# A change to a kernel

A Trainium2 kernel in raw Bass. Each change is traced through the code before it is run; then its result is given, and at the end why.

## The inputs

The reference program's inputs, by name, type and shape:

~~~text
L0_attn_a_x: float32 [8, 256, 128]
L0_attn_a_Mq: float32 [128, 512]
L0_attn_a_Mk: float32 [128, 512]
L0_attn_a_Mv: float32 [128, 128]
L0_attn_b_wq: float32 [128, 128]
L0_attn_b_w_down: float32 [128, 64]
L0_attn_b_wk_up: float32 [64, 128]
L0_attn_b_wv_up: float32 [64, 128]
L0_attn_b_wo: float32 [128, 128]
L0_ffn_w_gate: float32 [128, 8]
L0_ffn_b_gate: float32 [8]
L0_ffn_W1: float32 [8, 128, 512]
L0_ffn_b1: float32 [8, 512]
L0_ffn_W2: float32 [8, 512, 128]
L0_ffn_b2: float32 [8, 128]
~~~

## The kernel

This version passes the check below. Parts that the changes do not touch are left out, as marked.

~~~python
from contextlib import ExitStack
import numpy as np
import concourse.bass as bass
from concourse import mybir
ALU = mybir.AluOpType
ACT = mybir.ActivationFunctionType
AX = mybir.AxisListType
F32 = mybir.dt.float32
BF16 = mybir.dt.bfloat16
I32 = mybir.dt.int32
U32 = mybir.dt.uint32
P = 128
D = 128
B = 8
T = 256
NT = B * T // P
# ... lines 17 to 20 left out
RT = T // HA
SCALE_A = 1.0 / 8.0
NE = 8
MLP = 512
MC = MLP // P
# ... lines 26 to 31 stand in the diff
PAGE = 32
NPG = T // PAGE
SCALE_B = float(1.0 / np.sqrt(np.float32(DB)))
MASKED = -1e30
class Chain:
    def __init__(self, eng, sem):
        self.eng, self.sem, self.base, self.k = eng, sem, 0, 0
    def inc(self, ins):
        ins.then_inc(self.sem, 1)
        self.k += 1
    def wait(self):
        self.eng.wait_ge(self.sem, self.base + self.k)
# ... lines 44 to 48 left out
def build(nc, x_in, Mq_in, Mk_in, Mv_in, wq_in, wdown_in, wkup_in, wvup_in, wo_in,
          wg_in, bg_in, W1_in, b1_in, W2_in, b2_in, cst_in, sel_in, out, xs_dram):
    with ExitStack() as ctx:
        def sb(name, shape, dt=F32):
            return ctx.enter_context(nc.sbuf_tensor(name, shape, dt))
# ... lines 54 to 60 stand in the diff
        def const(name):
            a, b = CST[name]
            return cst[:, a:b]
        ident = const("ident")
# ... lines 65 to 71 left out
        xb = sb("xb", [D, 2, T])
# ... lines 73 to 76 left out
        E = sb("E", [P, 4, 2, 2, T])
# ... lines 78 to 88 left out
        zeros = sb("zeros", [P, D])
        lg = sb("lg", [P, 2, NE])
        lmax = sb("lmax", [P, 2])
        lsub = sb("lsub", [P, NT, NE])
        lexp = sb("lexp", [P, NT, NE])
        route_p = sb("route_p", [P, 2, NT])
# ... lines 95 to 99 left out
        above = sb("above", [P, NE, NT])
        tiles = sb("tiles", [P, 4, NE])
        place = sb("place", [P, 2, NE])
        mine = sb("mine", [P, 2, NE])
        pos_f = sb("pos_f", [P, 2])
        pos = sb("pos", [P, NT], U32)
        posb = sb("posb", [P, 2, 2], U32)
        past = sb("past", [P, SLOTS, NE])
        expert_f = sb("expert_f", [P, SLOTS])
        expert = sb("expert", [P, SLOTS], I32)
        skip = sb("skip", [P, NE])
# ... lines 111 to 122 stand in the diff
        wdown = sb("wdown", [D, LAT])
# ... lines 124 to 132 stand in the diff
        Vb = sb("Vb", [P, 2, 2, HB, 32])
        nm = sb("nm", [P, 2, HB])
        nmr = sb("nmr", [P, 2, HB])
        ms = sb("ms", [P, 2, P], BF16)
        mT = sb("mT", [P, 2, P], BF16)
        rsum = sb("rsum", [P, 2, HB])
        OTb = vs[:, :, :, :, :].rearrange("p s h c n -> p (s h c n)").rearrange(
            "p (a q t) -> p a q t", a=2, t=T)
        spare = OT[:, :, :, :, :].rearrange("p h j s i -> p (h j s i)").rearrange("p (k u c) -> p k u c", k=2, u=2)
        att, attT = spare[:, 0, :, :], spare[:, 1, :, :]
        qT = QT[:, :, :, :].rearrange("p a j t -> p (a j t)").bitcast(BF16).rearrange(
            "p (a n t) -> p a n t", a=2, t=T)
        kT = keys[:, :].bitcast(BF16).rearrange("p (a n h t) -> p a n h t", a=2, h=2, t=T)
        Eb = E[:, :, :, :, :].rearrange("p s h c q -> p (s h c q)")[:, 0:2 * 3 * 512].rearrange(
            "p (a k c) -> p a k c", a=2, c=512)
        pb = [ctx.enter_context(nc.psum_tensor(f"bank{i}", [P, 512], F32)) for i in range(4)]
        S4 = ctx.enter_context(nc.psum_tensor("S4", [P, 4, 512], F32))
        S = [S4[:, 0:2, :], S4[:, 2:4, :]]
        loaded = sem("loaded")
        x_loaded = [sem(f"x_loaded{g}") for g in range(4)]
        stored = sem("stored")
        norm = []
        for n in range(4):
            norm.append({k: sem(f"n{n}_{k}") for k in
                         ("stats", "go", "mv", "vareps", "rstd", "xn", "xt", "xnT")})
        a_xb = sem("a_xb")
        a_proj = sem("a_proj")
        a_evd = sem("a_evd")
        a_eva = sem("a_eva")
        a_scores = sem("a_scores")
        a_max = sem("a_max")
        a_exp = sem("a_exp")
        a_rden = sem("a_rden")
        a_vs = sem("a_vs")
        a_av = sem("a_av")
        a_ot = sem("a_ot")
        a_f = sem("a_f")
        a_x = sem("a_x")
        ffn = []
        for n in range(2):
            ffn.append({k: sem(f"f{n}_{k}") for k in
                        ("logits", "chain", "chain1", "chain2", "exp", "counts", "rank", "totals", "pos", "go",
                         "table", "scat0", "scat1",
                         "in0", "in1", "xt", "xgT", "h", "hb", "ht", "hT", "y", "yo",
                         "out0", "out1", "x")})
        gathered = [sem(f"gathered{c}") for c in range(B)]
        bs = {k: sem(f"b_{k}") for k in
              ("const", "chain0", "zero", "xb", "p1", "latT", "turnq", "p2", "turnk", "v", "vb", "chain", "split", "rep", "tq", "qT", "tk",
               "kT", "kTa", "s", "max", "mchain", "ms", "mt", "mT", "st", "exp", "pv", "ot", "on", "rsum", "att",
               "at", "attT", "y", "x")}
        b_loaded = sem("b_loaded")
        sel_loaded = sem("sel_loaded")
# ... lines 185 to 193 stand in the diff
                copies.append((t[:, :, u, :, 48:64], mask))
        copies.append((identb[:, :], ident))
# ... lines 196 to 201 stand in the diff
        def waits(eng, s, value):
            if not isinstance(value, int) or value > 0:
                eng.wait_ge(s, value)
        def live(tile):
            return not isinstance(tile, int) or 0 <= tile < SLOTS
        def there(b):
            return not isinstance(b, int) or 0 <= b < B
        def b_rounds(eng, round_):
# ... lines 210 to 214 left out
            for b in range(5, B + 1):
# ... lines 216 to 219 left out
        def b_parts(eng, chain, p, k):
# ... lines 221 to 225 left out
            if k == 0:
                flat = [turn[:, j, :, :, :].rearrange("p i u c -> p (i u c)") for j in range(2)]
                chain.inc(eng.tensor_tensor(rest[:, :, :, :].rearrange("p i u c -> p (i u c)"), flat[0], flat[1], ALU.add))
            for i in range(2):
                if k == 0:
                    chain.inc(eng.tensor_tensor(part(i, 0), view(turn[:, 0, :, :, :], i), view(turn[:, 1, :, :, :], i),
                                                ALU.add))
                elif k == 1:
                    chain.inc(eng.tensor_tensor(part(i, 1), view(rest, i), part(i, 0), ALU.subtract))
                    chain.inc(eng.tensor_tensor(view(rest2, i), view(rest, i), part(i, 0), ALU.subtract))
                else:
                    chain.inc(eng.tensor_tensor(part(i, 2), view(rest2, i), part(i, 1), ALU.subtract))
            chain.wait()
# ... lines 239 to 253 stand in the diff
        def _(sp):
            for g in range(4):
                sp.dma_start(x[:, 4 * g:4 * g + 4, :], x_view[:, 4 * g:4 * g + 4, :]).then_inc(x_loaded[g], 16)
            sp.dma_start(cst[:, :], cst_in).then_inc(loaded, 16)
# ... lines 258 to 264 stand in the diff
            sp.dma_start(wkv[:, D:2 * D], wvup_in).then_inc(b_loaded, 16)
            sp.dma_start(wo[:, :], wo_in).then_inc(b_loaded, 16)
            sp.dma_start(wg[:, :], wg_in).then_inc(w_loaded, 16)
            sp.dma_start(bg[:, :], bg_in.unsqueeze(0).to_broadcast([P, NE])).then_inc(w_loaded, 16)
            sp.dma_start(W1[:, :, :], W1_in.rearrange("e d m -> d e m")).then_inc(w_loaded, 16)
# ... lines 270 to 278 stand in the diff
                sp.wait_ge(f["scat1"], 16 * NT // 2)
# ... lines 280 to 295 stand in the diff
            sp.wait_ge(stored, 16 * B)
        def evacuate_a(eng, p, i, bank):
            copy = eng.tensor_copy if eng.engine == mybir.EngineType.DVE else eng.copy
            j0 = 4 * bank
# ... lines 300 to 311 left out
        def _(dve):
            def norm_stats(n, c, p):
                s = norm[n]
                for u in range(2):
                    dve.bn_stats(stat[:, p, u, :], x[:, bass.ds(c * 2 + u, 1), :].squeeze(1)).then_inc(s["stats"], 1)
                dve.wait_ge(s["stats"], c * 2 + 2)
                dve.sem_inc(s["go"], 1)
# ... lines 319 to 321 left out
            def norm_apply(n, c, p):
                s = norm[n]
                dve.wait_ge(s["rstd"], c + 1)
                if own(n, c):
                    if n == 1:
                        dve.wait_ge(copied, len(copies))
                elif isinstance(c, int) and c < 2:
                    if n > 0:
                        dve.wait_ge(norm[n - 1]["xt"], B)
                        if n == 2:
                            dve.wait_ge(ffn[0][f"scat{p}"], 16 * (NT // 2 - 2))
                else:
                    dve.wait_ge(s["xt"], c - 1)
                    if n % 2:
                        dve.wait_ge(ffn[n // 2][f"scat{p}"], (c - p) * 16)
# ... lines 337 to 342 stand in the diff
                chain = Chain(dve, f["chain1"])
                chain.restart(c * 7)
                dve.wait_ge(f["logits"], c + 1)
                chain.link(dve.tensor_tensor(lg[:, :, :], bank[:, 0:2 * NE].rearrange("p (t e) -> p t e", e=NE),
                                             bg[:, :].unsqueeze(1).to_broadcast([P, 2, NE]), ALU.add))
                chain.link(dve.tensor_reduce(lmax[:, :], lg[:, :, :], AX.X, ALU.max))
                lmb = lmax[:, :].unsqueeze(2).to_broadcast([P, 2, NE])
                chain.inc(dve.tensor_tensor(lsub[:, bass.ds(c * 2, 2), :], lg[:, :, :], lmb, ALU.subtract))
                chain.link(dve.tensor_tensor(cand[:, :, :], lg[:, :, :], lmb, ALU.is_equal))
                chain.link(dve.tensor_tensor(cand[:, :, :], cand[:, :, :],
                                             const("order").unsqueeze(1).to_broadcast([P, 2, NE]), ALU.mult))
                chain.link(dve.tensor_reduce(cmax[:, :], cand[:, :, :], AX.X, ALU.max))
                chain.link(dve.tensor_tensor(onehot[:, :, :], cand[:, :, :],
                                             cmax[:, :].unsqueeze(2).to_broadcast([P, 2, NE]), ALU.is_equal))
                assert chain.k == 7
                dve.tensor_tensor(pair[:, :], onehot[:, 0, :], onehot[:, 1, :], ALU.add).then_inc(f["counts"], 1)
            def route_places(n, c, p, bank):
                f = ffn[n]
# ... lines 361 to 363 left out
                chain.link(dve.tensor_tensor(place[:, 0, :], bank[:, 2 * NE:3 * NE], const("region"), ALU.add))
                chain.link(dve.tensor_tensor(place[:, 1, :], place[:, 0, :], onehot[:, 0, :], ALU.add))
                chain.link(dve.tensor_tensor(mine[:, :, :], place[:, :, :], onehot[:, :, :], ALU.mult))
                chain.link(dve.tensor_reduce(pos_f[:, :], mine[:, :, :], AX.X, ALU.add))
                last = dve.tensor_copy(pos[:, bass.ds(c * 2, 2)], pos_f[:, :])
                if not own(2 * n + 1, c):
                    last = dve.tensor_copy(posb[:, p, :], pos_f[:, :])
                last.then_inc(f["pos"], 1)
# ... lines 372 to 377 left out
            def a_norm(c):
                if there(c): norm_apply(0, c, c % 2)
                if there(c + 1):
                    dve.wait_ge(x_loaded[(c + 1) // 2], 16)
# ... lines 382 to 387 stand in the diff
            dve.wait_ge(x_loaded[1], 16)
            norm_stats(0, 2, 0)
            norm_apply(0, 1, 1)
            def a_evacuate(b, p, i):
                dve.wait_ge(a_proj, b * 5 + 2 * i + 1)
                evacuate_a(dve, p, i, 0).then_inc(a_evd, 1)
            def a_step(b, hp, p, lag, nxt):
# ... lines 395 to 407 left out
                if isinstance(b, int) and 4 * b + hp + 2 < B:
                    if 4 * b + hp + 3 < B:
# ... lines 410 to 428 left out
            def a_add(b, bank=pb[3]):
                dve.wait_ge(a_f, b + 1)
                xs = x[:, bass.ds(b * 2, 2), :]
# ... lines 432 to 460 left out
            def ffn_table(n):
                f = ffn[n]
# ... lines 463 to 465 left out
                link(dve.tensor_tensor(above[:, :, :], pb[3][:, 3 * NE:4 * NE].unsqueeze(2).to_broadcast([P, NE, NT]),
                                       const("steps").unsqueeze(1).to_broadcast([P, NE, NT]), ALU.is_gt))
                link(dve.tensor_reduce(tiles[:, 0, :], above[:, :, :], AX.X, ALU.add))
                link(dve.tensor_tensor_scan(tiles[:, 1, :], const("ones")[:, 0:NE], tiles[:, 0, :], 0.0,
                                            ALU.mult, ALU.add))
                chain.inc(dve.tensor_tensor(past[:, :, :],
                                            const("slots").unsqueeze(2).to_broadcast([P, SLOTS, NE]),
                                            tiles[:, 1, :].unsqueeze(1).to_broadcast([P, SLOTS, NE]), ALU.is_ge))
                link(dve.tensor_scalar(skip[:, :], tiles[:, 0, :], -float(P), float(REGION), ALU.mult, ALU.add))
                chain.inc(dve.tensor_reduce(expert_f[:, :], past[:, :, :], AX.X, ALU.add))
                link(dve.tensor_tensor(skipped[:, :, 0:NE - 1], past[:, :, 0:NE - 1],
                                       skip[:, 0:NE - 1].unsqueeze(1).to_broadcast([P, SLOTS, NE - 1]), ALU.mult))
                chain.inc(dve.tensor_scalar(expert[:, :], expert_f[:, :], float(NE - 1), None, ALU.min))
                link(dve.tensor_reduce(row_f[:, :], skipped[:, :, 0:NE - 1], AX.X, ALU.add))
                dve.scalar_tensor_tensor(out=row[:, :], in0=const("slots"), scalar=float(P), in1=row_f[:, :],
                                         op0=ALU.mult, op1=ALU.add).then_inc(f["table"], 1)
            def ffn_weights(n):
                f = ffn[n]
                chain = Chain(dve, f["chain"])
                chain.restart(9)
                dve.wait_ge(f["exp"], 2)
                chain.link(dve.tensor_reduce(route_p[:, 1, :], lexp[:, :, :], AX.X, ALU.add))
                chain.link(dve.reciprocal(route_p[:, 0, :], route_p[:, 1, :]))
# ... lines 489 to 500 stand in the diff
                        waits(dve, f["ht"], s - 1)
                        dve.tensor_tensor(hb[:, par, :], S4[:, par, :], b1[:, bass.ds(e, 1), :].squeeze(1), ALU.add
                                          ).then_inc(f["hb"], 1)
                    if live(s - 2):
                        e2 = dve.value_load(expert[0:1, bass.ds(s - 2, 1)], min_val=0, max_val=NE - 1)
                        dve.wait_ge(f["y"], s - 1)
                        if isinstance(s, int):
                            waits(dve, f[f"out{par}"], 16 * ((s - 2) // 2))
                        else:
                            dve.wait_ge(f[f"out{par}"], (s - 2 - par) * 8)
                        dve.tensor_tensor(yo[:, par, :], pb[1 + par][:, 0:D], b2[:, bass.ds(e2, 1), :].squeeze(1),
                                          ALU.add).then_inc(f["yo"], 1)
# ... lines 513 to 521 stand in the diff
            ffn_table(0)
            ffn_weights(0)
            ffn_tiles(0)
            def b_turn(b, i, src, done):
                dve.wait_ge(bs["latT"] if i == 0 else bs["v"], b + 1)
                cos = const("cos").rearrange("p (u d) -> p u d", u=2)
                sin = const("sin").rearrange("p (u r) -> p u r", u=2)
                for u in range(2):
                    v = src(u).rearrange("p (h d) -> p h d", d=DB)
                    o = [turn[:, k, i, u, :].rearrange("p (h d) -> p h d", d=DB) for k in range(2)]
                    c = cos[:, u, :].unsqueeze(1).to_broadcast([P, HB, DB])
                    sn = sin[:, u, 0:DB].unsqueeze(1).to_broadcast([P, HB, DB])
# ... lines 534 to 541 left out
            def b_repeat(b, p):
                dve.wait_ge(bs["split"], b + 1)
                waits(dve, bs["tk"], b * 2 - 2)
                for t, hi, mid in ((qs, (0, 1), (2, 3)), (ks, (0, 2), (1, 3))):
                    v = t[:, p, :, :, :].rearrange("p u h c -> p (u h) c")
                    dst = v[:, :, 8 * hi[1]:8 * hi[1] + 32].rearrange("p n (m d) -> p n m d", d=8)[:, :, 0:4:3, :]
                    dve.tensor_copy(dst, v[:, :, 0:8].unsqueeze(2).to_broadcast([P, 2 * HB, 2, 8]))
                    last = dve.tensor_copy(v[:, :, 8 * mid[1]:8 * mid[1] + 8], v[:, :, 8 * mid[0]:8 * mid[0] + 8])
                last.then_inc(bs["rep"], 1)
            def b_max(b, q):
                if q == 0:
                    waits(dve, bs["ms"], b)
# ... lines 554 to 561 left out
            def b_normal(b, u):
# ... lines 563 to 566 left out
                waits(dve, bs["at"], b)
                dve.tensor_tensor(att[:, u, :].rearrange("p (h d) -> p h d", d=DB), o[:, :, 0:DB],
                                  rsum[:, u, :].unsqueeze(2).to_broadcast([P, HB, DB]), ALU.mult
# ... lines 570 to 578 left out
            def b_round(b, p):
# ... lines 580 to 614 left out
                if l:
                    dve.wait_ge(bs["at"], b)
# ... lines 617 to 640 left out
            for c in range(B + 1):
                if c < B:
                    ffn_add(0, c)
                    dve.wait_ge(ffn[0]["x"], 2 * c + 2)
# ... lines 645 to 654 left out
            dve.sem_inc(bs["split"], 1)
# ... lines 656 to 658 left out
            for h in range(B, B + 2):
                router_first(1, h)
                router_second(1, h)
            dve.wait_ge(ffn[1]["chain1"], 7 * B)
            dve.sem_inc(ffn[1]["exp"], 1)
            ffn_table(1)
            ffn_weights(1)
            ffn_tiles(1)
            for c in range(B):
                ffn_add(1, c)
        @block.scalar
        def _(act):
            def norm_out(n, c, p, bank):
                s = norm[n]
                act.wait_ge(s["xt"], c + 1)
# ... lines 674 to 679 left out
                act.copy(dst, bank[:, 0:T].rearrange("p (t c) -> p t c", t=2)).then_inc(s["xnT"], 1)
# ... lines 681 to 685 left out
            def a_step(b, hp, p, lag, nxt):
# ... lines 687 to 691 left out
                for h in range(2):
                    for c in range(2):
                        k = 2 * h + c
                        last = act.activation(E[:, hp, h, c, :], S[hp % 2][:, h, c * T:(c + 1) * T], ACT.Exp,
# ... lines 696 to 701 left out
                if isinstance(b, int) and 4 * b + hp + 2 < B:
                    norm_out(0, 4 * b + hp + 2, hp % 2, pb[3])
                if isinstance(b, int) and 4 * b + hp < len(copies):
                    if 4 * b + hp == 0:
                        act.wait_ge(loaded, 64)
                        act.wait_ge(sel_loaded, 16)
                    act.copy(*copies[4 * b + hp]).then_inc(copied, 1)
# ... lines 709 to 719 left out
                a_step(7, hp, 1, True, False)
            def ffn_exp(n):
                f = ffn[n]
                act.wait_ge(f["exp"], 1)
# ... lines 724 to 742 stand in the diff
            ffn_tiles(0)
            def b_latent(b):
                act.wait_ge(bs["p1"], b + 1)
                waits(act, bs["p2"], b)
                act.copy(latT[:, :], pb[0][0:LAT, T:2 * T]).then_inc(bs["latT"], 1)
            def b_v(b, p):
                act.wait_ge(bs["p2"], b + 1)
                src = pb[0][:, :].rearrange("p (u i h d) -> p u i h d", u=2, i=2, d=DB)
                waits(act, bs["vb"], b - 1)
# ... lines 752 to 760 left out
            def b_exp(b, q):
                act.wait_ge(bs["st"], b * 4 + q + 1)
                waits(act, bs["pv"], b * 4 + q - 1)
                act.activation(Eb[:, q % 2, :, :], S4[:, 0:3, :], ACT.Exp, scale=SCALE_B).then_inc(bs["exp"], 1)
            def b_outT(b, p, q):
                act.wait_ge(bs["pv"], b * 4 + q + 1)
                act.copy(OTb[:, p, q, :], pb[1][:, 0:T]).then_inc(bs["ot"], 1)
# ... lines 768 to 797 left out
            for c in range(B):
                norm_out(2, c, c % 2, pb[2 + c % 2])
                if c in (0, 2): b_latent(c // 2)
                if c in (1, 4): b_v(c // 3, c // 3)
            b_rounds(act, b_round)
            norm_out(3, B - 1, 1, pb[2])
            ffn_exp(1)
# ... lines 805 to 810 stand in the diff
            pool.memset(sofar[:, :], 0.0).then_inc(pool_const, 1)
            pool.memset(xnT[:, NT:NT + 2, :], 0.0).then_inc(pool_const, 1)
            pool.wait_ge(pool_const, 5)
            def inverse_deviation(n, c, p):
                s = norm[n]
                pool.wait_ge(s["mv"], c + 1)
                pool.tensor_tensor(rstd[:, p, :], mv[:, p, :, 1], consts[:, 0, :], ALU.add).then_inc(s["vareps"], 1)
                pool.wait_ge(s["vareps"], c + 1)
                pool.tensor_tensor(rstd[:, p, :], rstd[:, p, :], consts[:, 1, :], ALU.pow).then_inc(s["rstd"], 1)
            def scatter(n, c, p):
                f = ffn[n]
                pool.wait_ge(f["pos"], c + 1)
# ... lines 823 to 830 stand in the diff
            pool.memset(ms[:, :, :], 0.0).then_inc(bs["const"], 1)
            pool.wait_ge(bs["const"], 2)
            pool.memset(Vb[:, :, :, :, DB:DB + 1], 1.0).then_inc(bs["const"], 1)
            def a_stage(b, p):
                pool.tensor_tensor(xb[:, p, :].rearrange("p (u t) -> p u t", u=2), xnT[:, bass.ds(b * 2, 2), :],
                                   zeros[:, :].unsqueeze(1).to_broadcast([P, 2, P]), ALU.add).then_inc(a_xb, 1)
            def a_values(g, q, p, reuse):
# ... lines 838 to 840 left out
                v = Va[:, p, :, :].unsqueeze(1).to_broadcast([P, 2, 2, HA * VA])
                r = rden[:, q, :].rearrange("p (h c) -> p h c", h=2).unsqueeze(3).to_broadcast([P, 2, 2, HA * VA])
                pool.tensor_tensor(vs[:, q, :, :, :], v, r, ALU.mult).then_inc(a_vs, 1)
            def a_batch(b, p, lag, ahead):
                for hp in range(4):
# ... lines 846 to 852 left out
                    if isinstance(b, int) and 4 * b + hp + 3 < B:
                        inverse_deviation(0, 4 * b + hp + 3, (hp + 3) % 2)
                    a_values(b * 4 + hp, hp, p, lag)
                    if hp == 1 and there(b - 3):
                        scatter(0, b - 3, 1 - p)
                    if hp == 2 and there(b - 1):
# ... lines 859 to 865 stand in the diff
            a_batch(7, 1, True, False)
            scatter(0, 5, 1)
            inverse_deviation(1, 7, 1)
            scatter(0, 6, 0)
            scatter(0, 7, 1)
            pool.wait_ge(a_scores, 4 * B)
# ... lines 872 to 893 stand in the diff
            def b_split(b, p):
                chain = Chain(pool, bs["chain"])
                chain.restart((b - 1) * 9)
                pool.wait_ge(bs["turnq"], b + 1)
# ... lines 898 to 900 left out
                waits(pool, bs["tk"], b * 2 - 2)
# ... lines 902 to 904 left out
                pool.sem_inc(bs["split"], 1)
            def b_maxima(b):
# ... lines 907 to 909 left out
                waits(pool, bs["mt"], b)
                parts = ms[:, :, 0:3 * HB].rearrange("p u (h k) -> p u h k", k=3)
                chain.link(pool.tensor_tensor(
                    parts[:, :, :, 0], nm[:, :, :], zeros[:, 0:2 * HB].rearrange("p (u h) -> p u h", u=2), ALU.add))
# ... lines 914 to 916 left out
                pool.sem_inc(bs["ms"], 1)
            def b_place_v(b, p):
                pool.wait_ge(bs["v"], b + 1)
                waits(pool, bs["pv"], b * 4 - 4)
                z = zeros[:, :].rearrange("p (h d) -> p h d", d=DB)
# ... lines 922 to 925 left out
            def b_round(b, p):
                if isinstance(b, int) and b == 5:
                    for c in range(2):
                        inverse_deviation(3, c, c)
# ... lines 930 to 933 left out
                if isinstance(b, int) and b in (5, 6):
                    inverse_deviation(3, b - 3, (b - 3) % 2)
                if there(b + 4):
                    pool.wait_ge(bs["latT"], b + 3)
                    b_stage(b + 4, p)
# ... lines 939 to 944 stand in the diff
                    scatter(1, 1, 1)
                    inverse_deviation(3, 5, 1)
                    for c in (2, 3):
                        scatter(1, c, c % 2)
                    inverse_deviation(3, 6, 0)
                    scatter(1, 4, 0)
                if isinstance(b, int) and b == 8:
                    inverse_deviation(3, 7, 1)
                    scatter(1, 5, 1)
            pool.wait_ge(norm[2]["xnT"], B)
            pool.wait_ge(bs["latT"], 1)
            b_stage(2, 0)
# ... lines 957 to 965 stand in the diff
                s = norm[n]
                pe.wait_ge(s["xn"], c + 1)
                if n % 2 == 0 and not (n == 0 and c < 2):
                    waits(pe, s["xnT"], c - (0 if n == 0 else 1))
                for u in range(2):
                    last = pe.transpose(bank[:, u * P:(u + 1) * P], normed(n, c, p)[:, u, :], ident)
                last.then_inc(s["xt"], 1)
            def logits(n, c, p, bank):
# ... lines 974 to 976 left out
                last.then_inc(ffn[n]["logits"], 1)
            def ranks(n, c, bank):
                f = ffn[n]
                pe.wait_ge(f["counts"], c + 1)
                waits(pe, f["chain2"], c * 5)
                pe.matmul(bank[:, 2 * NE:3 * NE], const("ones"), sofar[:, :], start=True, stop=False)
                pe.matmul(bank[:, 2 * NE:3 * NE], const("before"), pair[:, :], start=False, stop=True
                          ).then_inc(f["rank"], 1)
            def totals(n):
                f = ffn[n]
                pe.wait_ge(f["chain2"], 5 * B)
                pe.matmul(pb[3][:, 3 * NE:4 * NE], const("ones"), sofar[:, :], start=True, stop=True
                          ).then_inc(f["totals"], 1)
            pe.wait_ge(loaded, 64)
# ... lines 991 to 1036 left out
            def a_step(b, hp, p, lag, nxt):
# ... lines 1038 to 1043 left out
                for c in range(2):
                    for h in range(2):
                        rows = slice(64 * h, 64 * h + 64)
                        last = pe.matmul(S[hp % 2][:, h, c * T:(c + 1) * T],
                                         KH[rows, p, hp, 4 * c:4 * c + 4, :],
                                         QT[rows, p, :, hp * RT:(hp + 1) * RT], start=True, stop=True)
# ... lines 1050 to 1057 left out
                if hp == 2 and lag:
                    if there(b - 3):
                        pe.wait_ge(ffn[0]["pos"], b - 2)
                    if isinstance(b, int) and b == 1:
                        pe.wait_ge(norm[0]["xnT"], B)
# ... lines 1063 to 1067 left out
                if isinstance(b, int) and 4 * b + hp + 2 < B:
                    norm_transpose(0, 4 * b + hp + 2, hp % 2, pb[3])
            pe.wait_ge(pool_const, 5)
# ... lines 1071 to 1091 left out
            pe.wait_ge(ffn[0]["pos"], 6)
# ... lines 1093 to 1096 left out
            pe.wait_ge(ffn[0]["pos"], 7)
            logits(0, 7, 1, pb[3])
            ranks(0, 7, pb[3])
            totals(0)
# ... lines 1101 to 1107 stand in the diff
                    if live(s):
                        e = pe.value_load(expert[0:1, bass.ds(s, 1)], min_val=0, max_val=NE - 1)
                    if live(s + 1):
                        if isinstance(s, int):
                            pe.wait_ge(f[f"in{1 - par}"], 16 * ((s + 1) // 2 + 1))
# ... lines 1113 to 1119 stand in the diff
                        pe.matmul(S4[:, par, :], xgT[:, par, :], W1[:, bass.ds(e, 1), :].squeeze(1), start=True, stop=True
                                  ).then_inc(f["h"], 1)
                    if live(s - 1):
                        pe.wait_ge(f["hb"], s)
                        waits(pe, f["hT"], s - 2)
                        for c in range(MC):
                            last = pe.transpose(S4[:, 3 - par, c * P:(c + 1) * P],
                                                hb[:, 1 - par, c * P:(c + 1) * P], ident)
                        last.then_inc(f["ht"], 1)
                    if live(s - 2):
                        pe.wait_ge(f["hT"], s - 1)
                        waits(pe, f["yo"], s - 3)
                        for c in range(MC):
                            last = pe.matmul(pb[1 + par][:, 0:D], hT[:, par, c, :],
                                             W2[:, bass.ds(e2, 1), c, :].squeeze(1), start=(c == 0), stop=(c == MC - 1))
                        last.then_inc(f["y"], 1)
                    return e, before
                slot_steps(pe, step, SLOTS + 1)
            ffn_tiles(0)
            def b_q(b, p):
# ... lines 1140 to 1145 left out
                pe.matmul(pb[0][0:LAT, T:2 * T], wdown[:, :], xb[:, p, :], start=True, stop=True).then_inc(bs["p1"], 1)
# ... lines 1147 to 1153 left out
            def b_transpose(src, p, i, done):
                dst = pb[0][:, :].bitcast(BF16)
                for n in range(4):
                    for u in range(2):
                        last = pe.transpose(dst[:, n * T + u * P:n * T + (u + 1) * P],
# ... lines 1159 to 1168 left out
            def b_scores(b, p, q):
# ... lines 1170 to 1173 left out
                for d in range(2):
                    n = 2 * q + d
                    waits(pe, bs["max"], before + d)
                    pe.matmul(pb[2 + d][:, :], qT[:, p, n, P:T], kT[:, p, n, :, :], start=True, stop=True
                              ).then_inc(bs["s"], 1)
                waits(pe, bs["max"], before + 2)
                for d in range(2):
                    n = 2 * q + d
                    last = pe.matmul(S4[:, 3, d * T:(d + 1) * T], qT[:, p, n, 0:P], kT[:, p, n, :, 0:P],
# ... lines 1183 to 1187 left out
            def b_scoresT(b, p, q):
                if q == 0:
                    pe.wait_ge(bs["mT"], b + 1)
                waits(pe, bs["exp"], b * 4 + q)
# ... lines 1192 to 1218 left out
            def b_round(b, p):
# ... lines 1220 to 1228 left out
                if l:
                    waits(pe, bs["x"], b - 1)
# ... lines 1231 to 1239 left out
                if n and router_at(b, 0) is not None:
                    pe.wait_ge(norm[3]["xnT"], router_at(b, 0))
                    waits(pe, ffn[1]["pos"], router_at(b, 0) - 1)
# ... lines 1243 to 1247 left out
                if c:
                    waits(pe, bs["att"], b * 2 - 1)
# ... lines 1250 to 1264 left out
                if l:
# ... lines 1266 to 1269 left out
                    last.then_inc(bs["at"], 1)
# ... lines 1271 to 1293 left out
            def router_first(h):
# ... lines 1295 to 1298 left out
                if h == 2:
                    pe.wait_ge(pool_const, 6)
                if there(h - 2):
                    waits(pe, ffn[1]["pos"], h - 2)
                    logits(1, h - 2, h % 2, pb[3])
                if there(h - 1):
                    waits(pe, norm[3]["xnT"], h - 1)
# ... lines 1306 to 1313 left out
            pe.wait_ge(bs["const"], 3)
            pe.wait_ge(copied, len(copies))
            pe.wait_ge(bs["zero"], 1)
            for c in range(B):
# ... lines 1318 to 1327 left out
            for h in range(B, B + 2):
# ... lines 1329 to 1331 left out
            ffn_tiles(1)
def _constants():
    i = np.arange(P)
    cols = {}
    cols["ident"] = np.eye(P)
    cols["pick"] = np.concatenate([np.eye(P) * ((i // VA) % 2 == jj)[:, None] for jj in range(2)], 1)
    inv = 1.0 / 10000.0 ** (np.arange(0, DB, 2, dtype=np.float32) / DB)
    ang = np.outer(np.arange(T, dtype=np.float32), inv)
    cos, sin = np.repeat(np.cos(ang), 2, 1), np.repeat(np.sin(ang), 2, 1)
    sin[:, 0::2] *= -1
    page = np.arange(T)[:, None] // PAGE
    pages = np.arange(NPG)[None, :]
    zero = np.zeros((T, 8))
    qmask = np.concatenate([np.where(page < pages, MASKED, 0.0), zero], 1)
    kmask = np.concatenate([page == pages, zero], 1)
    for name, c in (("cos", cos), ("sin", sin), ("qmask", qmask), ("kmask", kmask)):
        cols[name] = np.concatenate([c[:P], c[P:]], 1)
    cols["order"] = np.tile(NE - np.arange(NE), (P, 1))
# ... lines 1350 to 1355 stand in the diff
def _select():
    s = np.zeros((P, HB, P), np.float32)
    for h in range(HB):
        s[3 * h:3 * h + 3, h, :] = 1.0
    return s.reshape(P, HB * P)
# ... lines 1361 to 1367 left out
def kernel(**inputs):
# ... lines 1369 to 1371 left out
    arrays = {f"in_{n}": np.ascontiguousarray(inputs[n]) for n in _INS}
    arrays["in_constants"] = np.concatenate(list(_constants().values()), 1).astype(np.float32)
    arrays["in_select"] = _select()
    args = [nc.dram_tensor(n, a.shape, mybir.dt.from_np(a.dtype), kind="ExternalInput").ap()
            for n, a in arrays.items()]
    out = nc.dram_tensor("out_0", (B, T, D), F32, kind="ExternalOutput").ap()
    xs = nc.dram_tensor("slots", (ROWS, D), F32).ap()
# ... lines 1379 to 1381 left out
~~~

## The check

Each version is built for the chip and then run in the instruction-level simulator with its race detector on. The run must end, and the outputs must be finite and agree with the reference within bounds. A version can fail by a data race, a semaphore race, a deadlock, NaN or inf, wrong values, a read of memory that it has not written, or a refusal by the build. The simulator fills memory that was never written with NaN and refuses most reads of bytes that still belong to an earlier tile. The race detector takes semaphore waits and drains, with what follows from them, as order. Queue order serves between TensorE's matmuls and transposes, except in the row-tile case below; on another engine it does not order a compute instruction's write after an earlier compute instruction's read, whatever the distance. It also counts as data races, when nothing orders them, two engines on one PSUM bank and 32-partition quadrant, reads included; two matmuls from different row tiles of one tiling mode into one bank and quadrant; and two Pool instructions in which different Q7 cores both read or both write the same 16 partitions, the cores being counted from each operand's start partition. A wait on an engine's compute instruction covers its earlier compute instructions. Most reads of SBUF or PSUM bytes last written under another tensor's name are refused, padding included.

## Change 1, to the kernel above

~~~diff
--- before.py
+++ after.py
@@ -26,6 +26,11 @@
 SLOTS = NT + NE - 1
 REGION = NT * P
 ROWS = NE * REGION + (SLOTS - NT) * P
+W = D + 1
+LAST = SLOTS - NT + 1
+PADS = NE - 1 + LAST
+FILLS = NE - 1 + 3
+TURN = 6
 HB = 16
 DB = D // HB
 LAT = 64
@@ -54,7 +59,7 @@
         def sem(name):
             return ctx.enter_context(nc.semaphore(name))
         x = sb("x", [P, NT, D])
-        xnb = sb("xnb", [P, 2, 2, D])
+        xnb = sb("xnb", [P, 2, 2, W])
         xnT = sb("xnT", [D, NT + 2, P])
         xnTb = sb("xnTb", [D, 2, 2, P])
         cst = sb("cst", [P, NCST])
@@ -111,12 +116,13 @@
         skipped = sb("skipped", [P, SLOTS, NE])
         row_f = sb("row_f", [P, SLOTS])
         row = sb("row", [P, SLOTS], I32)
-        xg = sb("xg", [P, 2, D])
+        xg = sb("xg", [P, 2, W])
+        token = sb("token", [P, TURN, 1], U32)
         xgT = sb("xgT", [D, 2, P])
         hb = sb("hb", [P, 2, MLP])
         hT = sb("hT", [P, 2, MC, P])
         yo = sb("yo", [P, 2, D])
-        yg = sb("yg", [P, NT, D])
+        yg = sb("yg", [P, NT, W])
         sel = sb("sel", [P, HB, P], BF16)
         identb = sb("identb", [P, P], BF16)
         wq = sb("wq", [D, HB * DB])
@@ -124,9 +130,11 @@
         wkv = sb("wkv", [LAT, 2 * D])
         wo = sb("wo", [D, D])
         latT = sb("latT", [LAT, T])
-        turn = sb("turn", [P, 2, 2, 2, D])
-        rest = sb("rest", [P, 2, 2, D])
-        rest2 = sb("rest2", [P, 2, 2, D])
+        ropes = sb("ropes", [P, 16 * D])
+        turn = ropes[:, 0:8 * D].rearrange("p (j i u d) -> p j i u d", j=2, i=2, u=2)
+        rest = ropes[:, 8 * D:12 * D].rearrange("p (i u d) -> p i u d", i=2, u=2)
+        rest2 = ropes[:, 12 * D:16 * D].rearrange("p (i u d) -> p i u d", i=2, u=2)
+        pad = ropes[:, 0:PADS * W].rearrange("p (k w) -> p k w", w=W)
         qs = sb("qs", [P, 2, 2, HB, 64], BF16)
         ks = sb("ks", [P, 2, 2, HB, 64], BF16)
         vst = sb("vst", [P, 2, 2, D])
@@ -185,9 +193,13 @@
         w_loaded = sem("w_loaded")
         pool_const = sem("pool_const")
         copied = sem("copied")
-        slots_zero = sem("slots_zero")
+        slots_zero = [sem(f"slots_zero{n}") for n in range(2)]
+        pads = sem("pads")
+        named = sem("named")
+        rows = [nc.dram_tensor(f"rows{n}", (ROWS, W), F32).ap() for n in range(2)]
+        y_dram = xs_dram
         block = ctx.enter_context(nc.Block())
-        copies = [(sel[:, 4 * k:4 * k + 4, :], yg[:, 4 * k:4 * k + 4, :]) for k in range(4)]
+        copies = [(sel[:, 4 * k:4 * k + 4, :], yg[:, 4 * k:4 * k + 4, 0:D]) for k in range(4)]
         for t, name in ((qs, "qmask"), (ks, "kmask")):
             for u in range(2):
                 mask = const(name)[:, 16 * u:16 * u + 16].unsqueeze(1).unsqueeze(1).to_broadcast([P, 2, HB, 16])
@@ -196,6 +208,10 @@
         def own(n, c):
             return n == 3 or (n == 1 and isinstance(c, int) and c >= B - 2)
         def normed(n, c, p):
+            if own(n, c):
+                return yg[:, 2 * c:2 * c + 2, 0:D]
+            return xnb[:, p, :, 0:D]
+        def rows_of(n, c, p):
             if own(n, c):
                 return yg[:, 2 * c:2 * c + 2, :]
             return xnb[:, p, :, :]
@@ -239,15 +255,15 @@
         def slot_steps(eng, step, last):
             held = None
             for s in range(-1, 3):
-                held = step(s, s % 2, held)
-            each = 6
+                held = step(s, s % TURN, held)
+            each = TURN
             with eng.Fori(0, (SLOTS - 5) // each) as k:
                 held = None
                 for i in range(each):
-                    held = step(k * each + (3 + i), (3 + i) % 2, held)
+                    held = step(k * each + (3 + i), (3 + i) % TURN, held)
             held = None
             for s in range(SLOTS - 2, last + 1):
-                held = step(s, s % 2, held)
+                held = step(s, s % TURN, held)
         x_view = x_in.rearrange("b (u p) d -> p (b u) d", p=P)
         out_view = out.rearrange("b (u p) d -> p (b u) d", p=P)
         @block.sync
@@ -258,7 +274,7 @@
             sp.dma_start(Mq[:, :], Mq_in).then_inc(loaded, 16)
             sp.dma_start(Mk[:, :], Mk_in).then_inc(loaded, 16)
             sp.dma_start(Mv[:, :], Mv_in).then_inc(loaded, 16)
-            sp.dma_start(yg[:, :, :], sel_in.rearrange("p (h k) -> p h k", h=HB)).then_inc(sel_loaded, 16)
+            sp.dma_start(yg[:, :, 0:D], sel_in.rearrange("p (h k) -> p h k", h=HB)).then_inc(sel_loaded, 16)
             sp.dma_start(wq[:, :], wq_in).then_inc(b_loaded, 16)
             sp.dma_start(wdown[:, :], wdown_in).then_inc(b_loaded, 16)
             sp.dma_start(wkv[:, 0:D], wkup_in).then_inc(b_loaded, 16)
@@ -270,9 +286,15 @@
             sp.dma_start(W2[:, :, :, :], W2_in.rearrange("e (c p) d -> p e c d", p=P)).then_inc(w_loaded, 16)
             sp.dma_start(b1[:, :, :], b1_in.unsqueeze(0).to_broadcast([P, NE, MLP])).then_inc(w_loaded, 16)
             sp.dma_start(b2[:, :, :], b2_in.unsqueeze(0).to_broadcast([P, NE, D])).then_inc(w_loaded, 16)
-            sp.wait_ge(pool_const, 1)
-            sp.dma_start(xs_dram.rearrange("(s p) d -> p s d", p=P),
-                         zeros[:, :].unsqueeze(1).to_broadcast([P, ROWS // P, D])).then_inc(slots_zero, 16)
+            sp.wait_ge(pads, 2)
+            for n in range(2):
+                tiles_of = rows[n].rearrange("(s p) w -> p s w", p=P)
+                for e in range(NE - 1):
+                    sp.dma_start(tiles_of[:, e * NT:(e + 1) * NT, :],
+                                 pad[:, e, :].unsqueeze(1).to_broadcast([P, NT, W])).then_inc(slots_zero[n], 16)
+                for k in range((NE - 1) * NT, ROWS // P, LAST):
+                    size = min(LAST, ROWS // P - k)
+                    sp.dma_start(tiles_of[:, k:k + size, :], pad[:, NE - 1:NE - 1 + size, :]).then_inc(slots_zero[n], 16)
             def ffn_loads(n):
                 f = ffn[n]
                 sp.wait_ge(f["scat0"], 16 * NT // 2)
@@ -280,16 +302,25 @@
                 sp.wait_ge(f["table"], 1)
                 def load(s, par):
                     at = sp.value_load(row[0:1, bass.ds(s, 1)], min_val=0, max_val=ROWS - P)
-                    waits(sp, f["xt"], s - 1)
-                    sp.dma_start(xg[:, par, :], xs_dram[bass.ds(at, P), :]).then_inc(f[f"in{par}"], 16)
+                    waits(sp, f["xgT"], s - 1)
+                    sp.dma_start(xg[:, par, :], rows[n][bass.ds(at, P), :]).then_inc(f[f"in{par}"], 16)
                 load(0, 0)
                 load(1, 1)
                 with sp.Fori(1, SLOTS // 2) as k:
                     load(k * 2, 0)
                     load(k * 2 + 1, 1)
                 load(SLOTS - 1, 0)
-            ffn_loads(0)
-            ffn_loads(1)
+            def ffn_return(n):
+                f = ffn[n]
+                sp.wait_ge(f["out0"], 16 * ((SLOTS + 1) // 2))
+                sp.wait_ge(f["out1"], 16 * (SLOTS // 2))
+                for c in range(B):
+                    sp.dma_start(yg[:, 2 * c:2 * c + 2, 0:D],
+                                 y_dram[c * T:(c + 1) * T, :].rearrange("(u p) d -> p u d", p=P)
+                                 ).then_inc(gathered[c], 16)
+            for n in range(2):
+                ffn_loads(n)
+                ffn_return(n)
             for c in range(B):
                 sp.wait_ge(ffn[1]["x"], 2 * c + 2)
                 sp.dma_start(out_view[:, 2 * c:2 * c + 2, :], x[:, 2 * c:2 * c + 2, :]).then_inc(stored, 16)
@@ -337,6 +368,9 @@
                 for u in range(2):
                     last = dve.tensor_scalar(normed(n, c, p)[:, u, :], x[:, bass.ds(c * 2 + u, 1), :].squeeze(1),
                                              mv[:, p, u, 0:1], rstd[:, p, u:u + 1], ALU.subtract, ALU.mult)
+                if n == 1 and not own(n, c):
+                    last = dve.tensor_copy(xnb[:, p, :, D:D + 1].bitcast(U32),
+                                           const("tokens")[:, bass.ds(c * 2, 2)].unsqueeze(2))
                 last.then_inc(s["xn"], 1)
             def route_logits(n, c, p, bank):
                 f = ffn[n]
@@ -382,6 +416,10 @@
                     norm_stats(0, c + 1, (c + 1) % 2)
             dve.wait_ge(pool_const, 3)
             a_norm(-1)
+            dve.wait_ge(loaded, 64)
+            dve.wait_ge(pads, 1)
+            dve.tensor_copy(pad[:, :, D:D + 1].bitcast(U32), const("padding").unsqueeze(2)).then_inc(pads, 1)
+            dve.tensor_copy(yg[:, :, D:D + 1].bitcast(U32), const("tokens").unsqueeze(2)).then_inc(named, 1)
             dve.wait_ge(x_loaded[0], 16)
             norm_stats(0, 1, 1)
             norm_apply(0, 0, 0)
@@ -489,12 +527,14 @@
             def ffn_tiles(n):
                 f = ffn[n]
                 dve.wait_ge(f["table"], 1)
-                def step(s, par, held):
+                def step(s, turn_at, held):
                     if live(s):
                         e = dve.value_load(expert[0:1, bass.ds(s, 1)], min_val=0, max_val=NE - 1)
+                    par = turn_at % 2
                     if live(s + 1):
                         dve.wait_ge(f["xt"], s + 2)
                         waits(dve, f["h"], s)
+                        dve.tensor_copy(token[:, (turn_at + 1) % TURN, :], xg[:, 1 - par, D:D + 1].bitcast(U32))
                         dve.tensor_copy(xgT[:, 1 - par, :], pb[0][:, 0:P]).then_inc(f["xgT"], 1)
                     if live(s):
                         dve.wait_ge(f["h"], s + 1)
@@ -513,9 +553,9 @@
                 slot_steps(dve, step, SLOTS + 1)
             def ffn_add(n, c):
                 f = ffn[n]
-                dve.wait_ge(gathered[c], 32 * n + 32)
+                dve.wait_ge(gathered[c], 16 * n + 16)
                 for t in (2 * c, 2 * c + 1):
-                    dve.scalar_tensor_tensor(out=x[:, t, :], in0=yg[:, t, :], scalar=route_p[:, 0, t:t + 1],
+                    dve.scalar_tensor_tensor(out=x[:, t, :], in0=yg[:, t, 0:D], scalar=route_p[:, 0, t:t + 1],
                                              in1=x[:, t, :], op0=ALU.mult, op1=ALU.add).then_inc(f["x"], 1)
             dve.wait_ge(ffn[0]["chain1"], 7 * B)
             dve.sem_inc(ffn[0]["exp"], 1)
@@ -724,19 +764,14 @@
                 act.activation(lexp[:, :, :], lsub[:, :, :], ACT.Exp).then_inc(f["exp"], 1)
             def ffn_tiles(n):
                 f = ffn[n]
-                def step(s, par, held):
-                    if live(s - 3):
-                        at = act.value_load(row[0:1, bass.ds(s - 3, 1)], min_val=0, max_val=ROWS - P)
+                def step(s, turn_at, held):
+                    par = turn_at % 2
                     if live(s - 1):
                         act.wait_ge(f["ht"], s)
                         waits(act, f["y"], s - 2)
                         act.activation(hT[:, 1 - par, :, :], S4[:, 3 - par, :].rearrange("p (c t) -> p c t", c=MC),
                                        ACT.Relu).then_inc(f["hT"], 1)
-                    if live(s - 3):
-                        act.wait_ge(f["yo"], s - 2)
-                        act.dma_start(xs_dram[bass.ds(at, P), :], yo[:, 1 - par, :]
-                                      ).then_inc(f[f"out{1 - par}"], 16)
-                slot_steps(act, step, SLOTS + 2)
+                slot_steps(act, step, SLOTS)
             norm_out(1, 6, 0, pb[1])
             norm_out(1, 7, 1, pb[1])
             ffn_exp(0)
@@ -805,6 +840,7 @@
             ffn_tiles(1)
         @block.gpsimd
         def _(pool):
+            pool.memset(pad[:, :, :], 0.0).then_inc(pads, 1)
             pool.memset(zeros[:, :], 0.0).then_inc(pool_const, 1)
             pool.memset(consts[:, 0, :], EPS).then_inc(pool_const, 1)
             pool.memset(consts[:, 1, :], -0.5).then_inc(pool_const, 1)
@@ -823,8 +859,8 @@
                 pool.sem_inc(f["go"], 1)
                 for u in range(2):
                     place = pos[:, 2 * c + u:2 * c + u + 1] if own(2 * n + 1, c) else posb[:, p, u:u + 1]
-                    pool.indirect_dma_start(out=xs_dram, out_offset=bass.IndirectOffsetOnAxis(place, 0),
-                                            in_=normed(2 * n + 1, c, p)[:, u, :], in_offset=None).then_inc(f[f"scat{p}"], 16)
+                    pool.indirect_dma_start(out=rows[n], out_offset=bass.IndirectOffsetOnAxis(place, 0),
+                                            in_=rows_of(2 * n + 1, c, p)[:, u, :], in_offset=None).then_inc(f[f"scat{p}"], 16)
             for c in range(3):
                 inverse_deviation(0, c, c % 2)
             pool.memset(Vb[:, :, :, :, :], 0.0).then_inc(bs["const"], 1)
@@ -859,7 +895,7 @@
                         inverse_deviation(1, b - 1, 1 - p)
             for b in range(3):
                 a_batch(b, b % 2, b > 0, True)
-            pool.wait_ge(slots_zero, 16)
+            pool.wait_ge(slots_zero[0], 16 * FILLS)
             with pool.Fori(0, 2) as h:
                 a_batch(h * 2 + 3, 1, True, True)
                 a_batch(h * 2 + 4, 0, True, True)
@@ -872,22 +908,19 @@
             pool.memset(keys[:, :], 0.0).then_inc(bs["zero"], 1)
             pool.wait_ge(ffn[0]["totals"], 1)
             pool.memset(sofar[:, :], 0.0).then_inc(pool_const, 1)
-            def gather(n, c):
+            def ffn_tiles(n):
                 f = ffn[n]
-                for t in (2 * c, 2 * c + 1):
-                    pool.indirect_dma_start(out=yg[:, t, :], out_offset=None, in_=xs_dram,
-                                            in_offset=bass.IndirectOffsetOnAxis(pos[:, t:t + 1], 0)
-                                            ).then_inc(gathered[c], 16)
-            def all_out(n):
-                f = ffn[n]
-                pool.wait_ge(f["out0"], 16 * ((SLOTS + 1) // 2))
-                pool.wait_ge(f["out1"], 16 * (SLOTS // 2))
-            all_out(0)
-            for c in range(B + 1):
-                if c < B:
-                    gather(0, c)
-                if c > 0:
-                    inverse_deviation(2, c - 1, (c - 1) % 2)
+                def step(s, turn_at, held):
+                    if live(s):
+                        pool.wait_ge(f["yo"], s + 1)
+                        pool.sem_inc(f["go"], 1)
+                        pool.indirect_dma_start(out=y_dram, out_offset=bass.IndirectOffsetOnAxis(token[:, turn_at, :], 0),
+                                                in_=yo[:, turn_at % 2, :], in_offset=None
+                                                ).then_inc(f[f"out{turn_at % 2}"], 16)
+                slot_steps(pool, step, SLOTS - 1)
+            ffn_tiles(0)
+            for c in range(B):
+                inverse_deviation(2, c, c % 2)
             def b_stage(b, p):
                 pool.tensor_tensor(xb[:, p, :].rearrange("p (u t) -> p u t", u=2), xnT[:, bass.ds(b * 2, 2), :],
                                    zeros[:, :].unsqueeze(1).to_broadcast([P, 2, P]), ALU.add).then_inc(bs["xb"], 1)
@@ -939,6 +972,7 @@
                 if there(b + 1):
                     b_maxima(b + 1)
                 if isinstance(b, int) and b == 6:
+                    pool.wait_ge(slots_zero[1], 16 * FILLS)
                     scatter(1, 0, 0)
                 if isinstance(b, int) and b == 7:
                     inverse_deviation(3, 4, 0)
@@ -957,9 +991,7 @@
             b_rounds(pool, b_round)
             for c in (6, 7):
                 scatter(1, c, c % 2)
-            all_out(1)
-            for c in range(B):
-                gather(1, c)
+            ffn_tiles(1)
         @block.tensor
         def _(pe):
             def norm_transpose(n, c, p, bank):
@@ -1101,7 +1133,8 @@
             def ffn_tiles(n):
                 f = ffn[n]
                 pe.wait_ge(f["table"], 1)
-                def step(s, par, held):
+                def step(s, turn_at, held):
+                    par = turn_at % 2
                     e, before, e2 = None, *(held or (None, None))
                     if live(s - 2) and e2 is None:
                         e2 = pe.value_load(expert[0:1, bass.ds(s - 2, 1)], min_val=0, max_val=NE - 1)
@@ -1113,7 +1146,7 @@
                         else:
                             pe.wait_ge(f[f"in{1 - par}"], (s + 1 - (1 - par)) * 8 + 16)
                         waits(pe, f["xgT"], s + 1)
-                        pe.transpose(pb[0][:, 0:P], xg[:, 1 - par, :], ident).then_inc(f["xt"], 1)
+                        pe.transpose(pb[0][:, 0:P], xg[:, 1 - par, 0:D], ident).then_inc(f["xt"], 1)
                     if live(s):
                         pe.wait_ge(f["xgT"], s + 1)
                         waits(pe, f["hb"], s - 1)
@@ -1350,6 +1383,8 @@
     cols["region"] = np.tile(REGION * np.arange(NE), (P, 1))
     cols["steps"] = np.tile(P * np.arange(NT), (P, 1))
     cols["slots"] = np.tile(np.arange(SLOTS), (P, 1))
+    cols["tokens"] = P * np.arange(NT)[None, :] + np.arange(P)[:, None]
+    cols["padding"] = B * T + P * np.arange(PADS)[None, :] + np.arange(P)[:, None]
     cols["ones"] = np.ones((P, P))
     cols["before"] = np.triu(np.ones((P, P)), 1)
     return cols
~~~

### Trace

1. Hunks in order.
- Constants `W`=129, `LAST`, `PADS`, `FILLS`, `TURN`.
- `xnb`, `xg`, `yg` widen to W; `token` [P,6,1] is new.
- `turn`, `rest`, `rest2` become views of `ropes`, and `pad` is a fourth view of it.
- `slots_zero` becomes two semaphores; `pads`, `named`, `rows[0..1]` are new; `y_dram = xs_dram`.
- `normed` is cut to 0:D and `rows_of` added; `slot_steps` turns modulo 6.
- SP: fills from `pad`, loads from `rows[n]`, new `ffn_return`.
- DVE: token columns, `pad` column, `token` copies, new `gathered` count.
- ACT: output DMA removed.
- Pool: scatters to `rows[n]`, new `ffn_tiles` scatter to `y_dram`, gathers and `all_out` removed.
- PE: `xg` cut to 0:D.
- Two constant tables.

2. Numbers. NT=16, NE=8, SLOTS=23, REGION=2048, ROWS=17280, which is 135 tiles. LAST=8, PADS=15, FILLS=10. The fill loop issues 7 DMAs plus those at k=112, 120, 128 (sizes 8, 8, 7). That is 10 per n, so `16 * FILLS` = 160 is exact, and all 135 tiles are covered.

3. Are the destination ids unique? Real ids are 0..2047; padding ids are 2048+128k+p, at most 3967, inside 17280 rows. Experts 0..6 each have one padding id block and at most one partial tile. Expert 7 and the unused slots use consecutive tiles: at most 7 unused plus one partial, so 8 in a row, distinct modulo 8. The Trainium skill's DMA page requires unique scatter indices within a DMA. They are also unique across the tiles.

4. Are the token columns written in time? `xnb[..., D:D+1]` is written before `last.then_inc(s["xn"], 1)` for n=1, c<6. For c=6,7 and for norm 3, the `yg` column is written once at the start. `named` has no waiter, but `scatter` waits for `f["pos"]`, a later DVE increment, which covers the earlier copy. The SP loads and returns touch `yg` only in 0:D, so the column survives. fp32 to U32 conversion is exact at these sizes, and a DMA moves the bits unchanged. The reuse of `xnb[p]` waits on `scat{p}` as printed.

5. `slot_steps`: prologue s=-1..2, loop 18//6=3 trips giving 3..20, tail from 21. Turn -1%6=5, so par=1, and (3+i)%6 holds across trips because each trip is 6. ACT runs to s=23, its last tile being s-1=22. Pool runs to s=22. DVE runs to 24.

6. Can `token` be overwritten while an output DMA still reads it? DVE at step s writes turn (s+1)%6, last used by tile s-5. At step s-1 DVE waited for `out` of that parity before writing `yo` of tile s-3. For s=10, step 9 has par=1 and waits (9-2-1)*8=48, so tiles 1, 3, 5 are done, and tile 5 is the one needed. Only one DMA per parity is in flight at that wait, so the count is not shared with a later one. Six turns suffice.

7. `xg` reuse: load(s) waits `xgT` ≥ s-1, so tile s-2 is finished. The token copy precedes the counted `xgT` copy on DVE, and the transpose precedes it through `xt`. For s=2 the wait is 1, supplied by DVE at s=-1: no cycle. Pool reads `token` after `yo` ≥ s+1, a DVE increment later than the token copy.

8. Removed waits. ACT's `yo` wait and Pool's `all_out` go; Pool still waits `yo` to 23, and SP waits `out0` ≥ 192 and `out1` ≥ 176 (12 and 11 tiles) before `ffn_return`. All 2048 token rows are then written. `gathered[c]` gets 16 per n, matching `16 * n + 16`. The second-round `y_dram` writes follow the DVE's `gathered` waits. SP's returns overwrite `yg` in round 1 only after its full `scat0`/`scat1` waits.

9. Startup. Pool's memset gives `pads`=1; DVE waits 1, adds one; SP waits 2. DVE needs `loaded` ≥ 64, all four DMAs issued on SP before that wait. No circular wait. The views fit: 15*129=1935 of 2048 floats, and all carry the name `ropes`, so the name rule is met. Semaphores grow by 3, and SBUF by roughly 240 bytes a partition.

10. Who ends the reads of `pad` before `turn` is written over it? `turn` is floats 0..1023 of `ropes`, hence `pad` blocks 0..6 and most of 7; `rest` and `rest2` cover the others. The fills of `rows[0]` are closed: `pool.wait_ge(slots_zero[0], 16 * FILLS)` precedes the Pool scatters, which SP and then DVE follow.

11. The fills of `rows[1]` read the same `pad` and increment `slots_zero[1]`. Its sole wait is on Pool, under `if isinstance(b, int) and b == 6`. `b_turn` on DVE writes `turn` from the first attention batches, after `dve.wait_ge(bs["latT"] if i == 0 else bs["v"], b + 1)`. That wait leads back to ACT, PE and Pool, none having waited on `slots_zero[1]` by then. Any new wait would stand in the diff, so the omitted lines cannot hold one on it.

12. Could an SP chain give the order? SP later issues loads whose `in0`/`in1` counts PE awaits, and DVE follows PE. That proves SP issued the second fills, not that their DMAs ended. The Trainium skill's DMA page says completion is not FIFO per issuing engine. It also says that a later descriptor's completion on one SDMA engine's queue shows earlier ones finished reading. This makes damage on a chip unlikely, since the loads use the same SP queue. The stated detector, however, orders by semaphore waits and drains, and credits queue order only to TensorE. A DMA read and a DVE write of the same `ropes` bytes are then unordered.

13. Second consequence: by round 6 Pool waits correctly before writing `rows[1]`, so the DRAM side (fill, then scatter, then load) is ordered. Only the source buffer is exposed.

14. Weighing. Token naming, turns, counts, fills and returns close. The one open place is the aliasing of `pad` with `turn`: the second fills' reads have no awaited completion before `b_turn` writes. In time those DMAs would be long done, so wrong values are not expected. The detector should report a data race on `ropes`. The doubt is whether it credits read order in one DMA queue.

Verdict before the run: it fails with a data race (chance of passing: 30 in 100).

### Result

The version passed the check. It also gave the right result on a Trainium2 chip.

## Why change 1 passed

A near version read memory that it had not written, or went out of bounds:

~~~text
RuntimeError: Attempt to read data for sbuf tensor xnb (id: 7) accessed memory that's partially uninitialized
~~~

From that version to this one:

~~~diff
--- before.py
+++ after.py
@@ -27,7 +27,8 @@
 REGION = NT * P
 ROWS = NE * REGION + (SLOTS - NT) * P
-W = D + 4
-REST = SLOTS - NT
-PADS = NE + REST
+W = D + 1
+LAST = SLOTS - NT + 1
+PADS = NE - 1 + LAST
+FILLS = NE - 1 + 3
 TURN = 6
 HB = 16
@@ -289,8 +290,10 @@
             for n in range(2):
                 tiles_of = rows[n].rearrange("(s p) w -> p s w", p=P)
-                for e in range(NE):
+                for e in range(NE - 1):
                     sp.dma_start(tiles_of[:, e * NT:(e + 1) * NT, :],
                                  pad[:, e, :].unsqueeze(1).to_broadcast([P, NT, W])).then_inc(slots_zero[n], 16)
-                sp.dma_start(tiles_of[:, NE * NT:NE * NT + REST, :], pad[:, NE:PADS, :]).then_inc(slots_zero[n], 16)
+                for k in range((NE - 1) * NT, ROWS // P, LAST):
+                    size = min(LAST, ROWS // P - k)
+                    sp.dma_start(tiles_of[:, k:k + size, :], pad[:, NE - 1:NE - 1 + size, :]).then_inc(slots_zero[n], 16)
             def ffn_loads(n):
                 f = ffn[n]
@@ -893,5 +896,5 @@
             for b in range(3):
                 a_batch(b, b % 2, b > 0, True)
-            pool.wait_ge(slots_zero[0], 16 * (NE + 1))
+            pool.wait_ge(slots_zero[0], 16 * FILLS)
             with pool.Fori(0, 2) as h:
                 a_batch(h * 2 + 3, 1, True, True)
@@ -970,5 +973,5 @@
                     b_maxima(b + 1)
                 if isinstance(b, int) and b == 6:
-                    pool.wait_ge(slots_zero[1], 16 * (NE + 1))
+                    pool.wait_ge(slots_zero[1], 16 * FILLS)
                     scatter(1, 0, 0)
                 if isinstance(b, int) and b == 7:
~~~

The easiest place to break is the widened scatter source. `rows_of` hands the whole last axis of `xnb` to `pool.indirect_dma_start`, so all `W` columns must be written first. With `W = D + 1`, the `tensor_scalar` writes of `normed` fill 0:D and the `tensor_copy` from `const("tokens")` fills `D:D+1`: 128 + 1 = 129. `last.then_inc(s["xn"], 1)` follows, and the scatter waits on the later `f["pos"]`. The near version had `W = D + 4`. One token column was written, three per row never were, and the scatter read 132. That fits "sbuf tensor xnb ... partially uninitialized"; the message names the tensor only, so the scatter as reader is likely. The rule comes from the check and the message.

The `pad` bytes under `turn` hold too. The fills of `rows[1]`, the loads into `xg` and the `gathered` DMAs are all issued on SP with 128 partitions outermost, so each uses 16 engines. The Trainium skill's DMA page says that when a later descriptor completes on an engine's queue, earlier ones have finished reading. DVE reaches `b_turn` only after `ffn_tiles(0)`, whose `f["xt"]` wait follows PE's waits on `in0` and `in1`. That the checker credits this is likely; no message shows it.

The trace in hindsight. Step 12 went wrong. It cited the rule that a later completion shows earlier reads finished, then dropped it and assumed the detector credits no DMA read order: "A DMA read and a DVE write of the same `ropes` bytes are then unordered." Only reads of `pad` had to end, not the fills' writes, and the clause about completion not being FIFO did not decide it, because the fills and the loads use the same 16 engines. The printed shapes show 128 partitions, hence 16 engines, for both fills and loads, and PE's `in0`/`in1` waits, then `f["xt"]`, carry the order to DVE. Steps 13 and 14 inherit the error in treating the missing `slots_zero[1]` wait as an open place; what steps 10 and 11 state is true. Step 4 visited the real risk but checked only when the token column is written, not that 0:D plus `D:D+1` is all of `W`. The counts in steps 2, 3, 5, 6 and 9 recount correctly: 10 fills, 160, ids up to 3967, the wait of 48, and 236 bytes.

To carry over. When rows are widened to carry an id, count that the writes cover every column the scatter sends. When a buffer is reused after a DMA read it, check whether a later awaited DMA on the same queue and the same engines already proves that read finished.
